# A change to a kernel

A Trainium2 kernel in Tile for eight cores. Each change is traced through the code before it is run; then its result is given, and at the end why.

## The inputs

From the reference program:

~~~python
kernel_name = 'mk_prb_d1_jaxref_r8_77c25b'
~~~

The reference program's inputs, by name, type and shape, before any split over the cores:

~~~text
L0_attn_source: bfloat16 [32, 256, 128]
L0_attn_Wq: bfloat16 [16, 128, 64]
L0_attn_bq: bfloat16 [16, 64]
L0_attn_Wk: bfloat16 [16, 128, 64]
L0_attn_bk: bfloat16 [16, 64]
L0_attn_Wv: bfloat16 [16, 128, 64]
L0_attn_bv: bfloat16 [16, 64]
L0_attn_Wc: bfloat16 [1024, 128]
L0_attn_bc: bfloat16 [128]
L0_ffn_gate_w: bfloat16 [8, 128]
L0_ffn_gate_b: bfloat16 [8]
L0_ffn_w1: bfloat16 [8, 256, 128]
L0_ffn_b1: bfloat16 [8, 256]
L0_ffn_w3: bfloat16 [8, 256, 128]
L0_ffn_b3: bfloat16 [8, 256]
L0_ffn_w2: bfloat16 [8, 128, 128]
L0_ffn_b2: bfloat16 [8, 128]
L0_ffn_sw1: bfloat16 [256, 128]
L0_ffn_sb1: bfloat16 [256]
L0_ffn_sw3: bfloat16 [256, 128]
L0_ffn_sb3: bfloat16 [256]
L0_ffn_sw2: bfloat16 [128, 128]
L0_ffn_sb2: bfloat16 [128]
~~~

## The kernel

This version passes the check below. Lines that stand in the diff are not repeated here, as marked.

~~~python
from concourse import bass, mybir
# ... lines 2 to 7 stand in the diff
A = mybir.ActivationFunctionType
Op = mybir.AluOpType
AX = mybir.AxisListType
ET = mybir.EngineType
# ... lines 12 to 17 stand in the diff
    phys_of = {}
    for phys in range(NODE):
        phys_of[PhysicalAddress.from_phys(phys).to_logical()] = phys
    return phys_of
def kernel(tc, ins, outs):
    nc = tc.nc
    PE, DVE, ACT, POOL, SP = nc.tensor, nc.vector, nc.scalar, nc.gpsimd, nc.sync
    g = {k.replace("L0_attn_", "").replace("L0_ffn_", "f_"): v for k, v in ins.items()}
    out = outs[0]
    with (
        tc.sbuf_pool(name="const", bufs=1) as cp,
        tc.sbuf_pool(name="work", bufs=3) as wp,
        tc.psum_pool(name="accp", bufs=1) as ap_,
        tc.psum_pool(name="ps", bufs=6) as pp,
        tc.tile_pool(name="dram", bufs=1, space=bass.MemoryType.DRAM) as dp,
    ):
        def ps(dt=F32):
            return pp.tile([128, 512 if dt == F32 else 1024], dt, name="ps", tag="ps")
        region = tc.manual_schedule(engines={ET.Pool})
        region.__enter__()
# ... lines 38 to 67 stand in the diff
        for nm in ("w1", "w3"):
            W = cp.tile([128, 9, 2, 128], BF, name=nm + "n")
            SP.dma_start(out=W[:, 0:8], in_=g["f_" + nm][:, :, :].rearrange("e (f two) d -> f e two d", two=2))
            SP.dma_start(out=W[:, 8], in_=g["f_s" + nm][:, :].rearrange("(f two) d -> f two d", two=2))
            b = cp.tile([128, 9, 2], BF, name=nm + "b")
            bn = nm.replace("w", "b")
            with nc.allow_non_contiguous_dma(reason="small"):
                SP.dma_start(out=b[:, 0:8], in_=g["f_" + bn][:, :].rearrange("e (f two) -> f e two", two=2))
                SP.dma_start(out=b[:, 8], in_=g["f_s" + bn][:].rearrange("(f two) -> f two", two=2))
            wn[nm] = (W, b)
        w2n = cp.tile([128, 9, 128], BF, name="w2n")
        SP.dma_start(out=w2n[:, 0:8], in_=g["f_w2"][:, :, :].rearrange("e d f -> d e f"))
        SP.dma_start(out=w2n[:, 8], in_=g["f_sw2"][:, :])
        brow = cp.tile([10, 128], BF, name="brow")
        SP.dma_start(out=brow[0:8], in_=g["f_b2"][:, :])
        SP.dma_start(out=brow[8:9], in_=g["bc"][:].unsqueeze(0))
        SP.dma_start(out=brow[9:10], in_=g["f_sb2"][:].unsqueeze(0))
        I128 = cp.tile([128, 128], BF, name="I128")
# ... lines 86 to 91 stand in the diff
        L2 = cp.tile([128, 2, 64], BF, name="L2")
        POOL.memset(M2[:], 0.0)
        POOL.memset(L1[:], 0.0)
        POOL.memset(L2[:], 0.0)
        for hh in (0, 64):
            h = slice(hh, hh + 64)
            POOL.affine_select(out=M2[h], in_=M2[h], pattern=[[1, 2], [2, 32]], base=0, channel_multiplier=-1,
                               compare_op=Op.is_ge, fill=-1e30)
            POOL.affine_select(out=L1[h], in_=L1[h], pattern=[[1, 2], [2, 64]], base=0, channel_multiplier=-1,
                               compare_op=Op.not_equal, fill=1.0)
            POOL.affine_select(out=L2[h], in_=L2[h], pattern=[[1, 2], [2, 64]], base=-64, channel_multiplier=-1,
                               compare_op=Op.not_equal, fill=1.0)
        POOL.tensor_copy(M1[:], M2[:])
        for hh in (0, 64):
            POOL.memset(M1[hh:hh + 1], -1e30)
            POOL.memset(L1[hh:hh + 1, :, 0:32], 0.0)
            POOL.memset(L1[hh:hh + 1, :, 32:64], 1.0)
        for _ in range(12):
            PE.matmul(ps()[:], lhsT=warm[:, 0:128], rhs=warm[:], start=True, stop=True)
        ioi = cp.tile([128, NH], I32, name="ioi")
        ioh = cp.tile([128, 128], BF, name="ioh")
        io = cp.tile([128, 24], F32, name="io")
        U = cp.tile([128, 128], BF, name="U")
        tri = cp.tile([128, 8, 8], F32, name="tri")
        H8 = cp.tile([128, 8], F32, name="H8")
        Self = cp.tile([128, 128], F32, name="Self")
        pcol = cp.tile([128, 1], I32, name="pcol")
        pf = cp.tile([128, 1], F32, name="pf")
        def dispatch_consts():
            POOL.iota(ioi[:], pattern=[[1, NH]], base=0, channel_multiplier=0)
            POOL.tensor_copy(io[:], ioi[:, 0:24])
            POOL.tensor_copy(ioh[:], ioi[:, 0:128])
            POOL.memset(U[:], 1.0)
            POOL.affine_select(out=U[:], in_=U[:], pattern=[[1, 128]], base=0, channel_multiplier=-1, compare_op=Op.is_gt, fill=0.0)
            POOL.memset(tri[:], 1.0)
            POOL.affine_select(out=tri[:], in_=tri[:], pattern=[[1, 8], [-1, 8]], base=0, channel_multiplier=0, compare_op=Op.is_gt, fill=0.0)
            POOL.memset(H8[:], 1.0)
            POOL.affine_select(out=H8[:], in_=H8[:], pattern=[[-16, 8]], base=0, channel_multiplier=1, compare_op=Op.is_ge, fill=0.0)
# ... lines 130 to 135 stand in the diff
            pmf = cp.tile([128, 1], F32, name="pmf")
            DVE.tensor_copy(pmf[:], pm[:])
            DVE.tensor_scalar(Self[:].rearrange("p (r l) -> p r l", l=16), io[:, 0:16].unsqueeze(1).to_broadcast([128, 8, 16]),
                              pmf[:], None, Op.is_equal)
        acc = ap_.tile([128, 8, 128], F32, name="acc")
        st = cp.tile([128, 8, 6], F32, name="st")
        mv = cp.tile([128, 8, 2], F32, name="mv")
        rstd = cp.tile([128, 8], F32, name="rstd")
        Xt = X[:].rearrange("p b i d -> p (b i) d")
        xnA = cp.tile([128, 8, 128], BF, name="xnA")
        cw = cp.tile([128, 8, 10], BF, name="cw")
        cwT = cp.tile([10, 8, 128], BF, name="cwT")
# ... lines 148 to 153 stand in the diff
            return ap.to_broadcast([128, 8, 8])
        def gate():
            gT = cp.tile([128, 9], BF, name="gT")
            xT = cp.tile([128, 8, 128], BF, name="xT")
            pt = ps(BF)
            for t in range(8):
                PE.transpose(pt[:, t * 128:(t + 1) * 128], Xt[:, t], I128[:])
            ACT.copy(xT[:].rearrange("d t p -> d (t p)"), pt[:])
            pt = ps(BF)
            PE.transpose(pt[:, 0:8], gwn[:], I128[0:8, 0:8])
            DVE.memset(gT[:, 8:9], 1.0)
            DVE.tensor_copy(gT[:, 0:8], pt[:, 0:8])
            pg = acc[:, 0:2].rearrange("p t d -> p (t d)")
            for t in range(8):
                PE.matmul(pg[:, t * 9:(t + 1) * 9], lhsT=xT[:, t], rhs=gT[:], start=True, stop=True)
            PE.matmul(pg[:, 128:136], lhsT=warm[:, 0:128], rhs=gT[:, 0:8], start=True, stop=True)
            yield
            lg = cp.tile([128, 8, 8], F32, name="lg")
            csum = cp.tile([128, 8], F32, name="csum")
            DVE.tensor_copy(csum[:], pg[:, 128:136])
            mc = cp.tile([128, 8, 8], F32, name="mc")
            DVE.tensor_tensor(mc[:], bc8(mv[:, :, 0:1]), bc8(csum[:].unsqueeze(1)), Op.mult)
            DVE.tensor_tensor(lg[:], pg[:, 0:72].rearrange("p (t e) -> p t e", e=9)[:, :, 0:8], mc[:], Op.subtract)
            DVE.tensor_tensor(lg[:], lg[:], bc8(rstd[:].unsqueeze(2)), Op.mult)
            m8 = cp.tile([128, 8], F32, name="m8")
            DVE.reduce_max(m8[:], lg[:], axis=AX.X)
            DVE.tensor_tensor(lg[:], lg[:], bc8(m8[:].unsqueeze(2)), Op.subtract)
            ex = cp.tile([128, 8, 8], F32, name="ex")
            ACT.activation(ex[:], lg[:], A.Exp)
            yield
            s8 = cp.tile([128, 8], F32, name="s8")
            DVE.reduce_sum(s8[:], ex[:], axis=AX.X)
            DVE.reciprocal(s8[:], s8[:])
            DVE.tensor_tensor(ex[:], ex[:], bc8(s8[:].unsqueeze(2)), Op.mult)
            bia = cp.tile([128, 8, 8], F32, name="bia")
            DVE.tensor_tensor(bia[:], ex[:], bc8(gbB[:].unsqueeze(1)), Op.add)
            top = cp.tile([128, 8, 8], F32, name="top")
            ti = cp.tile([128, 8, 8], U32, name="ti")
            for t in range(8):
                DVE.max(top[:, t], bia[:, t])
            for t in range(8):
                DVE.max_index(ti[:, t], top[:, t], bia[:, t])
            tf = cp.tile([128, 8, 2], F32, name="tf")
            DVE.tensor_copy(tf[:], ti[:, :, 0:2])
            oh = cp.tile([128, 2, 8, 8], F32, name="oh")
            for c in range(2):
                DVE.tensor_tensor(oh[:, c], bc8(tf[:, :, c:c + 1]), bc8(io[:, 0:8].unsqueeze(1)), Op.is_equal)
            mkb = cp.tile([128, 9, 8], BF, name="mkb")
            DVE.memset(mkb[:, 8], 0.0)
            DVE.tensor_tensor(mkb[:, 0:8], oh[:, 0], oh[:, 1], Op.add)
            yield
            pk = ps()
            PE.matmul(pk[:, 0:72], lhsT=U[:], rhs=mkb[:].rearrange("p t e -> p (t e)"), start=True, stop=False)
            for d in range(1, 9):
                PE.matmul(pk[:, 8 * d:72], lhsT=warm[:, 0:128], rhs=mkb[:, 0:9 - d].rearrange("p t e -> p (t e)"), start=False, stop=(d == 8))
            tmp = cp.tile([128, 2, 8, 8], F32, name="tmp")
            cwc = cp.tile([128, 2, 8], F32, name="cwc")
            exB = ex[:].unsqueeze(1).to_broadcast([128, 2, 8, 8])
            DVE.tensor_tensor(tmp[:], oh[:], exB, Op.mult)
            DVE.reduce_sum(cwc[:], tmp[:], axis=AX.X)
            DVE.memset(cw[:], 1.0)
            DVE.tensor_tensor(cw[:, :, 0:8], ex[:], mkb[:, 0:8], Op.mult)
            pkS = cp.tile([128, 72], F32, name="pkS")
            DVE.tensor_copy(pkS[:], pk[:, 0:72])
            nbi = cp.tile([128, 8], I32, name="nbi")
            DVE.tensor_scalar(nbi[:], pkS[:, 64:72], 127.0, None, Op.add)
            DVE.tensor_scalar(nbi[:], nbi[:], 7, None, Op.logical_shift_right)
            nbf = cp.tile([128, 8], F32, name="nbf")
            DVE.tensor_copy(nbf[:], nbi[:])
            t88 = cp.tile([128, 8, 8], F32, name="t88")
            base = cp.tile([128, 8], F32, name="base")
            DVE.tensor_tensor(t88[:], tri[:], bc8(nbf[:].unsqueeze(1)), Op.mult)
            DVE.reduce_sum(base[:], t88[:], axis=AX.X)
            incl = cp.tile([128, 8], F32, name="incl")
            DVE.tensor_tensor(incl[:], base[:], nbf[:], Op.add)
            bcmp = cp.tile([1, 24, 8], F32, name="bcmp")
            DVE.tensor_tensor(bcmp[:], incl[0:1].unsqueeze(1).to_broadcast([1, 24, 8]), io[0:1].unsqueeze(2).to_broadcast([1, 24, 8]), Op.is_le)
            bef = cp.tile([1, 24], F32, name="bef")
            DVE.reduce_sum(bef[:], bcmp[:], axis=AX.X)
            DVE.tensor_scalar(blk[:], bef[:], 7.0, None, Op.min)
            base128 = cp.tile([128, 8], F32, name="base128")
            DVE.tensor_scalar(base128[:], base[:], 128.0, None, Op.mult)
            pos = cp.tile([128, 8, 8], F32, name="pos")
            DVE.tensor_tensor(pos[:], pkS[:, 0:64].rearrange("p (t e) -> p t e", e=8), bc8(base128[:].unsqueeze(1)), Op.add)
            DVE.tensor_tensor(tmp[:], oh[:], pos[:].unsqueeze(1).to_broadcast([128, 2, 8, 8]), Op.mult)
            slot = cp.tile([128, 2, 8], F32, name="slot")
            DVE.reduce_sum(slot[:], tmp[:], axis=AX.X)
            si = cp.tile([128, 2, 16], I32, name="si")
            sif = si[:].rearrange("p a x -> p (a x)")
            DVE.tensor_copy(sif[:, 0:16], slot[:].rearrange("p c t -> p (c t)"))
            DVE.tensor_scalar(sif[:, 16:32], sif[:, 0:16], 7, None, Op.logical_shift_right)
            DVE.tensor_scalar(sif[:, 0:16], sif[:, 0:16], 127, None, Op.bitwise_and)
            lohi = cp.tile([128, 2, 16], BF, name="lohi")
            DVE.tensor_copy(lohi[:], si[:])
            LO = cp.tile([128, 16, 128], BF, name="LO")
            VAL = cp.tile([128, 16, 4, 24], BF, name="VAL")
            for q in range(2):
                DVE.tensor_tensor(LO[:, 8 * q:8 * q + 8], lohi[:, 0, 8 * q:8 * q + 8].unsqueeze(2).to_broadcast([128, 8, 128]),
                                  ioh[:].unsqueeze(1).to_broadcast([128, 8, 128]), Op.is_equal)
            one = VAL[:, :, 2]
            DVE.tensor_tensor(one, lohi[:, 1].unsqueeze(2).to_broadcast([128, 16, 24]), io[:].unsqueeze(1).to_broadcast([128, 16, 24]), Op.is_equal)
            DVE.tensor_scalar(VAL[:, :, 0], one, pf[:], None, Op.mult)
            DVE.tensor_tensor(VAL[:, :, 1], one, io[:, 0:16].unsqueeze(2).to_broadcast([128, 16, 24]), Op.mult)
            DVE.tensor_tensor(VAL[:, :, 3], one, cwc[:].rearrange("p c t -> p (c t)").unsqueeze(2).to_broadcast([128, 16, 24]), Op.mult)
            yield
            pi = ps()
            for q in range(16):
                PE.matmul(pi[:, 0:96], lhsT=LO[:, q], rhs=VAL[:, q].rearrange("p v b -> p (v b)"), start=(q == 0), stop=(q == 15))
            DVE.tensor_copy(tab[:].rearrange("p v b -> p (v b)"), pi[:, 0:96])
            sel_const()
            v1i = cp.tile([128, 24], I32, name="v1i")
            DVE.tensor_copy(v1i[:], tab[:, 1])
# ... lines 266 to 272 stand in the diff
            yield
            pj = ps()
            PE.matmul(pj[:, 0:NH], lhsT=Self[:], rhs=R8[:].rearrange("p x h -> p (x h)"), start=True, stop=True)
            DVE.tensor_copy(tokidx[:], pj[:, 0:NH])
            rowf = cp.tile([128, 24], F32, name="rowf")
            DVE.scalar_tensor_tensor(rowf[:], tab[:, 0], 16.0, tab[:, 1], Op.mult, Op.add)
            inv = cp.tile([128, 24], F32, name="inv")
            DVE.tensor_scalar(inv[:], tab[:, 2], -4096.0, 4096.0, Op.mult, Op.add)
            DVE.tensor_tensor(rowu[:], rowf[:], inv[:], Op.add)
            for q in range(3):
                POOL.indirect_copy(xs[:, 1008 * q:1008 * q + 1020], xnA[:].rearrange("d t p -> d (t p)"), tokidx[:, 63 * q:63 * q + 64],
                                   i_know_this_is_slow=True)
            yield
            pt = ps(BF)
            for t in range(8):
                PE.transpose(pt[0:10, t * 128:(t + 1) * 128], cw[:, t], I128[:])
            DVE.tensor_copy(cwT[:].rearrange("e t p -> e (t p)"), pt[0:10])
            yield
# ... lines 291 to 351 stand in the diff
                w //= 2
                t = wp.tile([128, n, w], F32, name="tr%d" % w)
                POOL.tensor_tensor(t[:], cur[:, :, 0:w], cur[:, :, w:2 * w], Op.add)
                cur = t[:]
            pend.append((dst, cur))
        pend = []
        def scores_0(p):
            E0 = wp.tile([128, 2, 4, 256], BF, name="E0", bufs=2)
# ... lines 360 to 367 stand in the diff
                                       accum_out=sums[:, p, 2 * hb + k, 0, h:h + 1])
        def scores_1(p):
# ... lines 370 to 377 stand in the diff
        def recips(p):
            while pend:
                dst, cur = pend.pop(0)
                DVE.reduce_sum(dst, cur, axis=AX.X)
            DVE.reciprocal(rec[:, p], sums[:, p])
        Vs = {}
        def values(p):
            V = wp.tile([128, 4, 2, 2, 64], BF, name="V")
            Vs[p] = V
            for hb in range(2):
                t = ps()
                for b in range(2):
                    for kt in range(2):
                        o = (2 * b + kt) * 128
                        PE.matmul(t[:, o:o + 128], lhsT=xnJ[:, 2 * hb + b, kt].rearrange("d i q -> d (i q)"),
                                  rhs=Wt["Wv"][:, 2 * p:2 * p + 2], start=True, stop=True)
                DVE.tensor_tensor(V[:, 2 * hb:2 * hb + 2].rearrange("k b t h d -> k (b t h) d"), t[:].rearrange("k (x d) -> k x d", d=64),
                                  rec[:, p, 2 * hb:2 * hb + 2].rearrange("k b t h -> k (b t h)").unsqueeze(2).to_broadcast([128, 8, 64]), Op.mult)
        def av(p):
            E0, E1 = Es[p]
            HT = wp.tile([128, 4, 2, 128], BF, name="HT", bufs=2)
            HTs[p] = HT
            for hb in range(2):
# ... lines 401 to 418 stand in the diff
                    PE.matmul(acc[:, 2 * b + i], lhsT=HTs[p][:, b, i], rhs=Wc[:, p], start=False, stop=False, skip_group_check=True)
        wT = cp.tile([128, 9, 5, 128], BF, name="wT")
        def prep_sub(k, e0, e1):
            W, b = wn[("w1", "w3")[k]]
            Wv_ = W[:, e0:e1].rearrange("f e two d -> f (e two) d")
            n = 2 * (e1 - e0)
            POOL.tensor_tensor(Wv_[:, :, 0:127], Wv_[:, :, 0:127], Wv_[:, :, 127:128].to_broadcast([128, n, 127]), Op.subtract)
            POOL.tensor_copy(Wv_[:, :, 127], b[:, e0:e1].rearrange("f e two -> f (e two)"))
        def prep_tr(e):
            pt = ps(BF)
            for k in range(2):
                PE.transpose(pt[:, k * 128:(k + 1) * 128], wn["w1"][0][:, e, k], I128[:])
                PE.transpose(pt[:, (2 + k) * 128:(3 + k) * 128], wn["w3"][0][:, e, k], I128[:])
            PE.transpose(pt[:, 512:640], w2n[:, e], I128[:])
            ACT.copy(wT[:, e].rearrange("d k f -> d (k f)"), pt[:, 0:640])
        Wb = cp.tile([128, NB, 5, 128], BF, name="Wb")
        def wload_blocks():
            for b in range(NB):
                e = nc.values_load(blk[0:1, b:b + 1], engines=[ET.SP], min_val=0, max_val=7)
                SP.dma_start(out=Wb[:, b].unsqueeze(1), in_=wT[:, bass.ds(e, 1)])
        xnPf = xnA[:].rearrange("d t p -> d (t p)")
# ... lines 440 to 497 stand in the diff
                                            in_offset=None, bounds_check=2047, oob_is_err=False)
# ... lines 499 to 534 stand in the diff
                scores_0(p + 1)
            if p == 0:
                next(gt)
# ... lines 538 to 588 stand in the diff
                for arm in tc.SwitchCoreId(ENG, n=128):
                    rank = arm.logical % 8
                    to = PhysicalAddress.from_phys(phys_of[arm.logical - rank], node_id=arm.node_id_4)
                    m = fab.reachable_engines(arm.pa.rid, int(arm.pa.se_id), to.rid, int(to.se_id))
                    n_eng = bin(m).count("1")
                    if rank == 0:
                        if c == 1:
                            cc.wait_entry_barrier(synchronizes=[R[:]])
                            for k in range(2):
                                cc.wait_inc(cc.sems[k], 3 * 16 + 4 * 8, acquire=[R[:]])
                            for r in range(1, 8):
                                SP.dma_start(out=out[4 * r:4 * r + 4].rearrange("b (p i) d -> p b i d", i=2),
                                             in_=R[:, r].rearrange("p (b i d) -> p b i d", b=4, i=2))
                            SP.dma_start(out=out[0:4].rearrange("b (p i) d -> p b i d", i=2),
                                         in_=Y[:].rearrange("p (b i d) -> p b i d", b=4, i=2))
                    else:
                        assert n_eng == (16 if rank < 4 else 8)
# ... lines 606 to 611 stand in the diff
~~~

## The check

Each version is built for the chip and then run in the instruction-level simulator with its race detector on. The run must end, and the outputs must be finite and agree with the reference within bounds. A version can fail by a data race, a semaphore race, a deadlock, NaN or inf, wrong values, a read of memory that it has not written, or a refusal by the build. The simulator fills memory that was never written with NaN and refuses most reads of bytes that still belong to an earlier tile. Tile gives a tile its slot at its first write; tiles of one tag take their slots in the order in which the code first writes them, while other ready work may be reordered; a deadlock over slots is found when the kernel is built.

## Change 1, to the kernel above

~~~diff
--- before.py
+++ after.py
@@ -2,6 +2,7 @@
 from concourse.libnrt import PhysicalAddress, fabric_of
 F32 = mybir.dt.float32
 BF = mybir.dt.bfloat16
+I16 = mybir.dt.int16
 I32 = mybir.dt.int32
 U32 = mybir.dt.uint32
 U16 = mybir.dt.uint16
@@ -12,6 +13,7 @@
 NODE = 128
 NB = 23
 NH = 192
+NS = 4
 def input_shard_spec():
     return {"L0_attn_source": (("core_a", "core_b", "hbm"), None, None)}
 def _targets():
@@ -38,30 +40,34 @@
         epst = cp.tile([128, 1], F32, name="epst")
         DVE.memset(epst[:], 1e-5)
         scr = cp.tile([128, 1], F32, name="scr")
+        sd = cp.tile([128, 8], F32, name="sd")
+        ACT.activation(scr[:], epst[:], A.Sqrt)
         warm = cp.tile([128, 512], BF, name="warm")
         DVE.memset(warm[:], 1.0)
         X = cp.tile([128, 4, 2, 128], BF, name="X")
         Xsrc = g["source"][:, :, :].rearrange("b (p i) d -> p b i d", i=2)
-        Wt = {w: cp.tile([128, 16, 64], BF, name=w + "s") for w in ("Wq", "Wk", "Wv")}
-        bkn = cp.tile([8, 128], BF, name="bkn")
+        Wr = {w: cp.tile([128, 16, 64], BF, name=w + "r") for w in ("Wk", "Wq", "Wv")}
+        Wt = {w: cp.tile([128, 16, 64], BF, name=w + "t") for w in ("Wk", "Wq", "Wv")}
+        br = {}
+        def wload(w, hh):
+            SP.dma_start(out=Wr[w][:, 8 * hh:8 * hh + 8], in_=g[w][8 * hh:8 * hh + 8].rearrange("h d k -> d h k"))
+        def bload(w):
+            br[w] = cp.tile([1, 16, 64], BF, name="b" + w)
+            ACT.dma_start(out=br[w][:], in_=g["b" + w[1]][:, :].unsqueeze(0))
         SP.dma_start(out=X[:, 0:2], in_=Xsrc[:, 0:2])
         ACT.dma_start(out=X[:, 2:4], in_=Xsrc[:, 2:4])
+        wload("Wk", 0)
+        bload("Wk")
+        wload("Wq", 0)
         gwn = cp.tile([8, 128], BF, name="gwn")
         ACT.dma_start(out=gwn[:], in_=g["f_gate_w"][:, :])
         gbB = cp.tile([128, 8], BF, name="gbB")
         ACT.dma_start(out=gbB[:], in_=g["f_gate_b"][:].partition_broadcast(128))
-        ACT.activation(scr[:], epst[:], A.Sqrt)
-        def wload(w, hh):
-            SP.dma_start(out=Wt[w][:, 8 * hh:8 * hh + 8], in_=g[w][8 * hh:8 * hh + 8].rearrange("h d k -> d h k"))
-        wload("Wk", 0)
-        wload("Wq", 0)
-        SP.dma_start(out=bkn[:], in_=g["bk"][:, :].rearrange("(p a) k -> p (a k)", a=2))
-        SP.dma_start(out=Wt["Wv"][0:127], in_=g["Wv"][:, 0:127, :].rearrange("h d k -> d h k"))
-        SP.dma_start(out=Wt["Wv"][127:128], in_=g["bv"][:, :].unsqueeze(0))
-        WvB = cp.tile([128, 16, 64], BF, name="WvB")
-        SP.dma_start(out=WvB[:], in_=g["Wv"][:, 127, :].partition_broadcast(128))
+        bload("Wv")
+        wload("Wv", 0)
         wload("Wk", 1)
         wload("Wq", 1)
+        wload("Wv", 1)
         Wc = cp.tile([128, 8, 128], BF, name="Wcs")
         SP.dma_start(out=Wc[:], in_=g["Wc"][:, :].rearrange("(p q) d -> q p d", q=128))
         wn = {}
@@ -86,6 +92,12 @@
         POOL.memset(I128[:], 1.0)
         POOL.affine_select(out=I128[:], in_=I128[:], pattern=[[1, 128]], base=0, channel_multiplier=-1,
                            compare_op=Op.is_equal, fill=0.0)
+        Wd = cp.tile([128, 128], BF, name="Wd")
+        POOL.affine_select(out=Wd[:], in_=I128[:], pattern=[[0, 128]], base=127, channel_multiplier=-1, compare_op=Op.is_gt, fill=-1.0)
+        POOL.memset(Wd[:, 127:128], 0.0)
+        e127 = cp.tile([1, 128], BF, name="e127")
+        POOL.memset(e127[:], 0.0)
+        POOL.memset(e127[:, 127:128], 1.0)
         M1 = cp.tile([128, 2, 32], BF, name="M1")
         M2 = cp.tile([128, 2, 32], BF, name="M2")
         L1 = cp.tile([128, 2, 64], BF, name="L1")
@@ -130,6 +142,10 @@
             POOL.affine_select(out=H8[:], in_=H8[:], pattern=[[16, 8]], base=15, channel_multiplier=-1, compare_op=Op.is_ge, fill=0.0)
             POOL.iota(pcol[:], pattern=[[0, 1]], base=0, channel_multiplier=1)
             POOL.tensor_copy(pf[:], pcol[:])
+        iot = cp.tile([128, 1024], I16, name="iot")
+        zero = cp.tile([128, 256], BF, name="zero")
+        def late_consts():
+            POOL.iota(iot[:], pattern=[[1, 1024]], base=0, channel_multiplier=0)
         def sel_const():
             pm = cp.tile([128, 1], I32, name="pm")
             DVE.tensor_scalar(pm[:], pcol[:], 15, None, Op.bitwise_and)
@@ -148,6 +164,7 @@
         blk = cp.tile([1, 24], I32, name="blk")
         tokidx = cp.tile([128, NH], U16, name="tokidx")
         xs = cp.tile([128, 16 * NH], BF, name="xs")
+        tok = cp.tile([128, 24], F32, name="tok")
         tab = cp.tile([128, 4, 24], F32, name="tab")
         rowu = cp.tile([128, 24], U32, name="rowu")
         def bc8(ap):
@@ -266,7 +283,6 @@
             DVE.tensor_scalar(v1i[:], v1i[:], 7, None, Op.bitwise_and)
             v1f = cp.tile([128, 24], F32, name="v1f")
             DVE.tensor_copy(v1f[:], v1i[:])
-            tok = cp.tile([128, 24], F32, name="tok")
             DVE.scalar_tensor_tensor(tok[:], v1f[:], 128.0, tab[:, 0], Op.mult, Op.add)
             R8 = cp.tile([128, 24, 8], F32, name="R8")
             DVE.tensor_tensor(R8[:], tok[:].unsqueeze(2).to_broadcast([128, 24, 8]), H8[:].unsqueeze(1).to_broadcast([128, 24, 8]), Op.mult)
@@ -291,61 +307,71 @@
             for t in range(8):
                 PE.matmul(acc[:, t], lhsT=cwT[:, t], rhs=brow[:], start=False, stop=False, skip_group_check=True)
         xn = cp.tile([128, 8, 128], BF, name="xn")
-        xnT = cp.tile([128, 8, 128], BF, name="xnT")
         xnJ = cp.tile([128, 4, 2, 2, 64], BF, name="xnJ")
-        for t in range(8):
-            DVE.bn_stats(st[:, t], Xt[:, t])
-        gt = gate()
-        next(gt)
-        for t in range(8):
-            DVE.bn_aggr(mv[:, t], st[:, t])
-        ACT.activation(rstd[:], mv[:, :, 1], A.Sqrt, bias=epst[:])
-        DVE.reciprocal(rstd[:], rstd[:])
-        ACT.activation(scr[:], epst[:], A.Exp)
-        for hb in range(2):
-            for t in range(4 * hb, 4 * hb + 4):
+        def norm(hb):
+            T = range(4 * hb, 4 * hb + 4)
+            for t in T:
+                DVE.bn_stats(st[:, t], Xt[:, t])
+            for t in T:
+                DVE.bn_aggr(mv[:, t], st[:, t])
+            r = rstd[:, 4 * hb:4 * hb + 4]
+            ACT.activation(sd[:, 4 * hb:4 * hb + 4], mv[:, 4 * hb:4 * hb + 4, 1], A.Sqrt, bias=epst[:])
+            DVE.reciprocal(r, sd[:, 4 * hb:4 * hb + 4])
+            for t in T:
                 DVE.tensor_scalar(xn[:, t], Xt[:, t], mv[:, t, 0:1], rstd[:, t:t + 1], Op.subtract, Op.mult)
+            DVE.memset(xn[:, 4 * hb:4 * hb + 4, 127:128], 1.0)
+        def xtrans(hb):
             pt = ps(BF)
             for t in range(4):
                 PE.transpose(pt[:, t * 128:(t + 1) * 128], xn[:, 4 * hb + t], I128[:])
-            d = xnT[:, 4 * hb:4 * hb + 4].rearrange("d t p -> d (t p)")
-            if hb:
-                DVE.tensor_copy(d, pt[:, 0:512])
-            else:
-                ACT.copy(d, pt[:, 0:512])
-        bkT = cp.tile([128, 8], F32, name="bkT")
-        pt = ps(BF)
-        PE.transpose(pt[:, 0:8], bkn[:], I128[0:8, 0:8])
-        DVE.tensor_copy(bkT[:], pt[:, 0:8])
+            DVE.tensor_copy(xnJ[:, 2 * hb:2 * hb + 2].rearrange("d b j i q -> d b i j q"),
+                            pt[:, 0:512].rearrange("d (b i j q) -> d b i j q", b=2, i=2, j=2))
+        def wprep(w, hh):
+            t = ps()
+            PE.matmul(t[:], lhsT=Wd[:], rhs=Wr[w][:, 8 * hh:8 * hh + 8], start=True, stop=(w == "Wq"))
+            if w != "Wq":
+                PE.matmul(t[:], lhsT=e127[:], rhs=br[w][:, 8 * hh:8 * hh + 8], start=False, stop=True)
+            ACT.copy(Wt[w][:, 8 * hh:8 * hh + 8].rearrange("d h k -> d (h k)"), t[:])
+        norm(0)
+        wprep("Wk", 0)
+        wprep("Wq", 0)
+        xtrans(0)
+        norm(1)
+        ACT.activation(scr[:], sd[:, 7:8], A.Exp)
+        xtrans(1)
+        gt = gate()
         def seed():
             for hb in range(2):
                 PE.matmul(acc[:, 4 * hb:4 * hb + 4], lhsT=I128[:], rhs=X[:, 2 * hb:2 * hb + 2], start=True, stop=False,
                           skip_group_check=True)
         QTs, KTs, Es, HTs = {}, {}, {}, {}
+        xnJf = xnJ[:].rearrange("d b j i q -> d (b j i q)")
         def kproj(p):
             KTs[p] = wp.tile([128, 4, 2, 2, 64], BF, name="KT", bufs=2)
             for hb in range(2):
                 t = ps()
-                PE.matmul(t[:], lhsT=Wt["Wk"][:, 2 * p:2 * p + 2], rhs=xnT[:, 4 * hb:4 * hb + 4], start=True, stop=True)
-                DVE.tensor_scalar(KTs[p][:, 2 * hb:2 * hb + 2].rearrange("d b j i q -> d b i j q"),
-                                  t[:].rearrange("d (b i j q) -> d b i j q", b=2, i=2, j=2), bkT[:, p:p + 1], None, Op.add)
+                PE.matmul(t[:], lhsT=Wt["Wk"][:, 2 * p:2 * p + 2], rhs=xnJf[:, 512 * hb:512 * hb + 512], start=True, stop=True)
+                DVE.tensor_copy(KTs[p][:, 2 * hb:2 * hb + 2].rearrange("d b j i q -> d (b j i q)"), t[:])
         def qproj(p):
-            QTs[p] = wp.tile([128, 4, 2, 128], BF, name="QT", bufs=2)
+            QTs[p] = wp.tile([128, 4, 2, 2, 64], BF, name="QT", bufs=2)
             for hb in range(2):
                 t = ps()
-                PE.matmul(t[:], lhsT=Wt["Wq"][:, 2 * p:2 * p + 2], rhs=xnT[:, 4 * hb:4 * hb + 4], start=True, stop=True)
-                ACT.copy(QTs[p][:, 2 * hb:2 * hb + 2].rearrange("d b i q -> d (b i q)"), t[:])
+                PE.matmul(t[:], lhsT=Wt["Wq"][:, 2 * p:2 * p + 2], rhs=xnJf[:, 512 * hb:512 * hb + 512], start=True, stop=True)
+                ACT.copy(QTs[p][:, 2 * hb:2 * hb + 2].rearrange("d b j i q -> d (b j i q)"), t[:])
         sums = cp.tile([128, 8, 4, 2, 2], F32, name="sums")
         rec = cp.tile([128, 8, 4, 2, 2], F32, name="rec")
-        def scores_j(p, kt, b, ds_):
-            ds_ = [d.rearrange("k (i w) -> k i w", i=2) for d in ds_]
+        def scores(p, kt, bs, banks):
+            nb, w = len(bs), 256 - 128 * kt
+            ds_ = [u[:, 0:nb * w].rearrange("k (b w) -> k b w", b=nb) for u in banks]
             lh = [slice(0, 64), slice(64, 128)]
-            for d, h in zip(ds_, lh):
-                PE.matmul(d, lhsT=KTs[p][h, b, kt].rearrange("d i q -> d (i q)"), rhs=QTs[p][h, b, :, 64 * kt:128], start=True, stop=False)
-            for d, h in zip(ds_, lh):
-                PE.matmul(d[:, :, 0:32], lhsT=L1[h].rearrange("d i q -> d (i q)"), rhs=M1[h], start=False, stop=False)
-            for d, h in zip(ds_, lh):
-                PE.matmul(d[:, :, 32:64], lhsT=L2[h].rearrange("d i q -> d (i q)"), rhs=M2[h], start=False, stop=True)
+            for k, b in enumerate(bs):
+                for d, h in zip(ds_, lh):
+                    PE.matmul(d[:, k], lhsT=KTs[p][h, b, kt].rearrange("d i q -> d (i q)"),
+                              rhs=QTs[p][h, b, kt:2].rearrange("d j i q -> d (j i q)"), start=True, stop=False, skip_group_check=True)
+            for o, L, M in ((0, L1, M1), (32, L2, M2)):
+                for d, h in zip(ds_, lh):
+                    PE.matmul(d[:, :, 0:128].rearrange("k b (i q) -> k b i q", i=2)[:, :, :, o:o + 32], lhsT=L[h].rearrange("d i q -> d (i q)"),
+                              rhs=M[h].unsqueeze(1).to_broadcast([64, nb, 2, 32]), start=False, stop=True, skip_group_check=True)
         def tree(src, n, w, dst):
             cur = src
             while w > 32:
@@ -360,8 +386,7 @@
             Es[p] = [E0]
             for hb in range(2):
                 t = (ps(), ps())
-                for k in range(2):
-                    scores_j(p, 0, 2 * hb + k, [u[:, 256 * k:256 * k + 256] for u in t])
+                scores(p, 0, (2 * hb, 2 * hb + 1), t)
                 for h in range(2):
                     for k in range(2):
                         ACT.activation(E0[:, h, 2 * hb + k], t[h][:, 256 * k:256 * k + 256], A.Exp, scale=0.125,
@@ -370,8 +395,7 @@
             E1 = wp.tile([128, 2, 4, 128], BF, name="E1")
             Es[p].append(E1)
             t = (ps(), ps())
-            for b in range(4):
-                scores_j(p, 1, b, [u[:, 128 * b:128 * b + 128] for u in t])
+            scores(p, 1, range(4), t)
             for h in range(2):
                 ACT.activation(E1[:, h].rearrange("k b q -> k (b q)"), t[h][:], A.Exp, scale=0.125)
                 tree(E1[:, h], 4, 128, sums[:, p, :, 1, h])
@@ -401,18 +425,13 @@
                 t = ps()
                 for k in range(2):
                     b = 2 * hb + k
-                    d = t[:, 256 * k:256 * k + 256].rearrange("k (i q) -> k i q", i=2)
+                    d = t[:, 256 * k:256 * k + 256]
                     for h in range(2):
-                        PE.matmul(d[64 * h:64 * h + 64], lhsT=Vs[p][:, b, 0, h], rhs=E0[:, h, b].rearrange("k (i q) -> k i q", i=2),
-                                  start=True, stop=False)
+                        PE.matmul(d[64 * h:64 * h + 64], lhsT=Vs[p][:, b, 0, h], rhs=E0[:, h, b], start=True, stop=False)
                     for h in range(2):
-                        PE.matmul(d[64 * h:64 * h + 64, :, 64:128], lhsT=Vs[p][:, b, 1, h],
-                                  rhs=E1[:, h, b].rearrange("k (i q) -> k i q", i=2), start=False, stop=True)
-                d = HT[:, 2 * hb:2 * hb + 2].rearrange("d b i q -> d (b i q)")
-                if hb == 0 and p % 2:
-                    ACT.copy(d, t[:])
-                else:
-                    DVE.tensor_copy(d, t[:])
+                        PE.matmul(d[64 * h:64 * h + 64, 128:256], lhsT=Vs[p][:, b, 1, h], rhs=E1[:, h, b], start=False, stop=True)
+                d = HT[:, 2 * hb:2 * hb + 2].rearrange("d b i (j q) -> d b j i q", j=2)
+                DVE.tensor_copy(d, t[:].rearrange("d (b j i q) -> d b j i q", b=2, j=2, i=2))
         def project(p):
             for b in range(4):
                 for i in range(2):
@@ -440,58 +459,67 @@
         Y = cp.tile([128, 1024], BF, name="Y")
         R = cp.tile([128, 8, 1024], BF, name="R")
         yd = dp.tile([2048, 128], BF, name="yd")
+        SP.dma_start(out=yd[:, :].rearrange("(p x c) d -> p x (c d)", x=8, c=2), in_=zero[:].unsqueeze(1).to_broadcast([128, 8, 256]))
+        OH = cp.tile([128, NB - 4 * NS, 8, 128], BF, name="OH")
         scatters = []
         def blocks(u):
             return range(4 * u, min(4 * u + 4, NB)) if u < 6 else range(4)
-        H = {}
-        def up(u):
+        def unit(u):
             n = 128 * len(blocks(u))
-            hs, cps = {}, {}
-            for k in (3, 2, 0, 1):
-                hs[k] = ps()
+            def mm(k):
+                t = ps()
                 if u < 6:
                     for i, b in enumerate(blocks(u)):
-                        PE.matmul(hs[k][:, 128 * i:128 * i + 128], lhsT=Wb[:, b, k], rhs=xs[:, 128 * b:128 * b + 128], start=True, stop=True)
+                        PE.matmul(t[:, 128 * i:128 * i + 128], lhsT=Wb[:, b, k], rhs=xs[:, 128 * b:128 * b + 128], start=True, stop=True)
                 else:
-                    PE.matmul(hs[k][:], lhsT=wT[:, 8, k], rhs=xnPf[:, (u - 6) * 512:(u - 5) * 512], start=True, stop=True)
-                if k != 1:
-                    cps[k] = wp.tile([128, 512], BF, name="h%d" % k)
-                    ACT.copy(cps[k][:, 0:n], hs[k][:, 0:n])
-            l_ = wp.tile([128, 512], BF, name="l")
-            l = l_[:, 0:n]
-            u__ = wp.tile([128, 512], BF, name="u")
-            u_ = u__[:, 0:n]
-            DVE.tensor_tensor(u_, cps[0][:, 0:n], cps[2][:, 0:n], Op.mult)
+                    PE.matmul(t[:], lhsT=wT[:, 8, k], rhs=xnPf[:, (u - 6) * 512:(u - 5) * 512], start=True, stop=True)
+                return t[:, 0:n]
+            def tl(nm, **k):
+                return wp.tile([128, 512], BF, name=nm, **k)[:, 0:n]
+            h = [mm(0), mm(2)]
+            c = [tl("h0", bufs=2), tl("h2", bufs=2)]
+            for k in range(2):
+                ACT.copy(c[k], h[k])
+            u_ = tl("u")
+            DVE.tensor_tensor(u_, c[0], c[1], Op.mult)
             DVE.tensor_scalar(u_, u_, 7.0, None, Op.min)
-            DVE.tensor_tensor(l, hs[1][:, 0:n], cps[3][:, 0:n], Op.mult)
+            th = tl("th")
+            ACT.activation(th, u_, A.Tanh, scale=0.851)
+            yield
+            h1, h3 = mm(1), mm(3)
+            c3 = tl("h3", bufs=2)
+            ACT.copy(c3, h3)
+            l = tl("l")
+            DVE.tensor_tensor(l, h1, c3, Op.mult)
             DVE.tensor_scalar(l, l, -7.0, 1.0, Op.max, Op.add)
-            DVE.tensor_scalar(l, l, 8.0, None, Op.min)
-            H[u] = (u_, l, n)
-        def tanh(u):
-            u_, l, n = H[u]
-            th = wp.tile([128, 512], BF, name="th")
-            ACT.activation(th[:, 0:n], u_, A.Tanh, scale=0.851)
-            H[u] += (th,)
-        def gated(u):
-            u_, l, n, th_ = H[u]
-            th = th_[:, 0:n]
-            DVE.tensor_scalar(th, th, 0.5, 0.5, Op.mult, Op.add)
-            DVE.tensor_tensor(th, th, u_, Op.mult)
-            a = wp.tile([128, 512], BF, name="a")
-            DVE.tensor_tensor(a[:, 0:n], th, l, Op.mult)
-            H[u] = a
-        def down(u):
-            a = H[u]
+            DVE.tensor_scalar(l, l, 8.0, 0.5, Op.min, Op.mult)
+            yield
+            v = tl("v")
+            w = tl("w")
+            DVE.tensor_tensor(v, u_, l, Op.mult)
+            DVE.tensor_tensor(w, v, th, Op.mult)
+            yield
             if u >= 6:
                 for k in range(4):
-                    PE.matmul(acc[:, 4 * (u - 6) + k], lhsT=a[:, k * 128:(k + 1) * 128], rhs=wT[:, 8, 4], start=False, stop=False, skip_group_check=True)
+                    for a in (v, w):
+                        PE.matmul(acc[:, 4 * (u - 6) + k], lhsT=a[:, k * 128:(k + 1) * 128], rhs=wT[:, 8, 4], start=False, stop=False, skip_group_check=True)
                 return
             t = ps()
             yS = wp.tile([128, 4, 128], BF, name="yS")
             m = len(blocks(u))
             for i, b in enumerate(blocks(u)):
-                PE.matmul(t[:, 128 * i:128 * i + 128], lhsT=a[:, 128 * i:128 * i + 128], rhs=Wb[:, b, 4], start=True, stop=True)
-            DVE.tensor_tensor(yS[:, 0:m], t[:, 0:128 * m].rearrange("s (b d) -> s b d", d=128),
+                for a in (v, w):
+                    PE.matmul(t[:, 128 * i:128 * i + 128], lhsT=a[:, 128 * i:128 * i + 128], rhs=Wb[:, b, 4], start=(a is v), stop=(a is w))
+            if u >= NS:
+                ACT.copy(yS[:, 0:m].rearrange("s b d -> s (b d)"), t[:, 0:n])
+                for c in range(2):
+                    for i, b in enumerate(blocks(u)):
+                        for k in range(4 * c, 4 * c + 4):
+                            PE.matmul(acc[:, k], lhsT=OH[:, b - 4 * NS, k], rhs=yS[:, i], start=False, stop=(b == NB - 1), skip_group_check=True)
+                    if u == 5:
+                        yield
+                return
+            DVE.tensor_tensor(yS[:, 0:m], t[:, 0:n].rearrange("s (b d) -> s b d", d=128),
                               tab[:, 3, 4 * u:4 * u + m].unsqueeze(2).to_broadcast([128, m, 128]), Op.mult)
             for i, b in enumerate(blocks(u)):
                 x = POOL.indirect_dma_start(out=yd[:, :], out_offset=bass.IndirectOffsetOnAxis(ap=rowu[:, b:b + 1], axis=0), in_=yS[:, i],
@@ -499,36 +527,26 @@
                 for y in scatters:
                     tc.declare_no_dep(x.ins, y.ins, reason="each slot has a row of its own")
                 scatters.append(x)
-        def experts():
-            for s_ in range(9):
-                if s_ >= 1:
-                    tanh(s_ - 1)
-                    gated(s_ - 1)
-                if s_ < 8:
-                    up(s_)
-                    yield
-                if s_ >= 1:
-                    down(s_ - 1)
-                    yield
+        def onehot(b):
+            DVE.tensor_scalar(OH[:, b - 4 * NS].rearrange("s t p -> s (t p)"), iot[:], tok[:, b:b + 1], tab[:, 3, b:b + 1], Op.is_equal, Op.mult)
         kproj(0)
         qproj(0)
+        scores_0(0)
         next(gt)
-        scores_0(0)
-        DVE.memset(xn[:, :, 127:128], 1.0)
-        pt = ps(BF)
-        for t in range(8):
-            PE.transpose(pt[:, t * 128:(t + 1) * 128], xn[:, t], I128[:])
-        for hb in range(2):
-            DVE.tensor_copy(xnJ[:, 2 * hb:2 * hb + 2].rearrange("d b j i q -> d b i j q"),
-                            pt[:, 512 * hb:512 * hb + 512].rearrange("d (b i j q) -> d b i j q", b=2, i=2, j=2))
+        next(gt)
+        wprep("Wv", 0)
         dispatch_consts()
-        next(gt)
-        POOL.tensor_sub(Wt["Wv"][0:127], Wt["Wv"][0:127], WvB[0:127])
         kproj(1)
         scores_1(0)
         qproj(1)
         seed()
-        ffn = experts()
+        next(gt)
+        POOL.memset(zero[:], 0.0)
+        pending = [unit(u) for u in (6, 7, 0, 1, 2, 3, 4, 5)]
+        def ffn(n):
+            for _ in range(n):
+                while pending and next(pending[0], "end") == "end":
+                    pending.pop(0)
         for p in range(8):
             recips(p)
             if p < 7:
@@ -538,51 +556,57 @@
             values(p)
             if p > 0:
                 project(p - 1)
+            if p == 1:
+                for w in ("Wk", "Wq", "Wv"):
+                    wprep(w, 1)
             if p == 3:
                 next(gt)
-            if p == 5:
+            if p == 4:
                 next(gt, None)
-            if p > 4:
-                next(ffn)
+            if p > 2:
+                ffn(2)
             if p < 6:
                 kproj(p + 2)
             if p < 7:
                 scores_1(p + 1)
+            if p < 3:
+                prep_sub(0, 6 - 3 * p, 9 - 3 * p)
+                prep_sub(1, 6 - 3 * p, 9 - 3 * p)
             if p == 0:
                 for i in range(2):
                     POOL.tensor_copy(xnA[:].rearrange("d (b i) (j q) -> d b i j q", i=2, j=2)[:, :, i], xnJ[:, :, :, i])
-            if p < 3:
-                prep_sub(0, 3 * p, 3 * p + 3)
-                prep_sub(1, 3 * p, 3 * p + 3)
+            if p == 3:
+                late_consts()
             av(p)
             if p < 6:
                 qproj(p + 2)
             if 1 <= p < 4:
-                for e in range(3 * p - 3, 3 * p):
+                for e in range(9 - 3 * p, 12 - 3 * p):
                     prep_tr(e)
             if p == 2:
                 next(gt)
             if p == 3:
                 wload_blocks()
-            if p == 4:
                 next(gt, None)
-            if p > 4:
-                next(ffn)
-                next(ffn)
+            if p > 2:
+                ffn(2)
+            if p > 5:
+                for b in range(4 * NS, NB)[p - 6::2]:
+                    onehot(b)
         project(7)
-        next(gt, None)
-        for _ in ffn:
-            pass
-        region.__exit__(None, None, None)
+        while len(pending) > 1:
+            ffn(1)
         Yt = cp.tile([128, 2, 8, 128], BF, name="Yt")
         SP.dma_start(out=Yt[:].rearrange("p c t d -> p (c t) d"), in_=yd[:, :].rearrange("(p x) d -> p x d", x=16))
-        def combine(c):
+        ffn(3)
+        for c in range(2):
             for k in range(2):
-                PE.matmul(acc[:, 4 * c:4 * c + 4], lhsT=I128[:], rhs=Yt[:, k, 4 * c:4 * c + 4], start=False, stop=(k == 1), skip_group_check=True)
+                PE.matmul(acc[:, 4 * c:4 * c + 4], lhsT=I128[:], rhs=Yt[:, k, 4 * c:4 * c + 4], start=False, stop=False, skip_group_check=True)
+        ffn(1)
+        region.__exit__(None, None, None)
         phys_of = _targets()
         fab = fabric_of(nc.trn_type)
         ENG = [ET.Pool, ET.SP]
-        combine(0)
         DVE.tensor_copy(Y[:, 0:512], acc[:, 0:4].rearrange("p t d -> p (t d)"))
         with tc.collective(replica_groups=[list(range(8))], shared_outs=[R[:]], sems=2) as cc:
             def send(c):
@@ -606,6 +630,6 @@
                         cc.remote_dma(R[:, rank, 512 * c:512 * c + 512], Y[:, 512 * c:512 * c + 512], remote_sem=cc.sems[c],
                                       pid=to.pnc, routing_id=to.rid, dma_engine_mask=m)
             send(0)
-            combine(1)
+            ffn(1)
             ACT.copy(Y[:, 512:1024], acc[:, 4:8].rearrange("p t d -> p (t d)"))
             send(1)
~~~

### Trace

1. Inventory by hunk.
 - Names: `I16` and `NS = 4` are added.
 - Loads: raw weights go to `Wr`, biases to `br`, prepared weights to `Wt`; `bkn` and `WvB` go.
 - Constants: `Wd` and `e127` on Pool; new tiles `iot` and `zero`; `late_consts` writes `iot`; `tok` moves out of `gate()`.
 - Norm and projection: `norm`, `xtrans` feed `xnJ`, `wprep` feeds `Wt`; `xnT` and `bkT` go.
 - Scores: `scores` works on several batches at a time in `ps` banks.
 - `av`: the query order becomes (j, i, q).
 - Expert output: `yd` is filled from `zero`; `OH` is added; `unit` replaces `up`/`tanh`/`gated`/`down`.
 - Main loop: `ffn(n)` drives `pending`; `POOL.memset(zero[:], 0.0)` is added.
 - Tail: `Yt` load, combine into `acc`, final `ffn` calls.

2. Weight preparation. `Wd` comes from `I128` with `base=127, channel_multiplier=-1, compare_op=Op.is_gt, fill=-1.0`. The predicate is 127 - p > 0, so rows 0..126 keep the identity and row 127 becomes -1. Column 127 is then zeroed. The product gives W[m] - W[127] for m < 127 and 0 for m = 127. `e127` adds the bias in row 127 for `Wk` and `Wv`. Since `xn[..., 127:128]` is 1.0 and a normalised row sums to zero, x[127] is minus the sum of the others, so the algebra holds. Dropping the query-independent bias for `Wq` matches the old code, which loaded no `bq`. Pool writes SBUF only, and ACT evacuates a [128, 512] fp32 bank. `wprep(w, 1)` at p = 1 comes before `kproj(4)`, `qproj(4)` and `values(4)`, the first users of heads 8..15; `kproj(p + 2)` at p = 1 makes index 3, heads 6 and 7. This closes.

3. Norm order. `norm(0)` needs `X[:, 0:2]`, `epst` and `st`, all written earlier. `sd` is written by the two Sqrt activations before `ACT.activation(scr[:], sd[:, 7:8], A.Exp)`. `gate()` now starts after `rstd` and `mv` are complete. Its first part uses `Xt`, `I128`, `gwn` and `warm`. Nothing is read early here.

4. Scores in one bank. For kt = 0, nb = 2 and w = 256, so two batches fill 512 columns. For kt = 1, nb = 4 and w = 128, again 512. Question: does a second `start=True` in the same bank ruin the first batch? The second batch's start clears the written bits over the whole bank, as the Trainium skill's PSUM page states, so batch 0's columns have clear bits when the mask matmul arrives with `start=False`; they would be overwritten, not added to. That page also says any matmul write sets the bits of its columns.

5. Testing step 4 by hand: batch 0 writes columns 0..255 and sets them. Batch 1 clears the bank's bits and sets 256..511. The L1/M1 matmul then covers columns 0..31 and 64..95 of each batch. In batch 0 those bits are clear, so the data is replaced by the mask alone. The old `scores_j` finished one batch's masks before the next batch's start, so it never hit this. On the chip's rule the diagonal block's scores of batch 0 lose Q·K. In the kt = 1 case batches 0..2 lose theirs. The values would be finite but wrong, provided the builder's `start` maps straight to the bank-wide clear. The passing code offers a check: `pg` writes eight `start=True` groups into one bank but nothing accumulates afterwards, so it does not contradict this. In `av`, k = 1 starts only after k = 0 has finished. This is a real value fault under that mapping, reached wherever the simulator follows the bank rule.

6. `unit` and the yields. Each unit yields three times. Calls `ffn(2)` twice for p = 3..7 make 20: units 6, 7, 0, 1, 2, 3 use 18 and unit 4 has two. The `while` loop gives unit 4 its third yield, then finishes it and gives unit 5 its first. `ffn(3)` takes unit 5 to the yield after c = 0. The next `ffn(1)` issues c = 1, and the last one only ends the generator. So both halves of `acc` get all blocks before their copies.

7. One-hot path. `iot` is written at p = 3. `onehot` runs at p = 6 for b = 16, 18, 20, 22 and at p = 7 for 17, 19, 21. Unit 4's read of `OH` comes after the loop. `tok` and `tab` are written in the gate part issued before p = 3's expert calls. An empty slot has `tab[:, 3]` = 0 and adds nothing. This closes.

8. The fill of `yd`. The new line is `SP.dma_start(out=yd[:, :].rearrange(...), in_=zero[:].unsqueeze(1).to_broadcast([128, 8, 256]))`. Shapes agree: 128 · 8 · 2 rows of 128. Who writes `zero` first? It is created by `zero = cp.tile([128, 256], BF, name="zero")`. `late_consts` writes only `iot`. The only write is `POOL.memset(zero[:], 0.0)`, standing after `seed()` and a `next(gt)`. The fill stands at kernel-body level just after `yd = dp.tile(...)`, before `kproj(0)` is called; it is not inside a function.

9. So in trace order the DMA reads `zero` before any write. Tile's tracking makes the later memset wait for the DMA (write after read), never the reverse. The tile gets its slot only at its first write, so the read meets a tile with no bytes of its own. Whatever the handling, the 256 columns per partition have never been written. This holds on every schedule and every core.

10. Consequence if it ran on: `yd` rows not scattered by units 0..3 (those whose pairs fall in blocks 16..22) would hold NaN, and `Yt` would carry it into `acc`. The scatter rows themselves depend on the fill only as write after write on `yd`.

11. Weighing. The read of `zero` before its memset is certain and stands at the start of the program, ahead of the scores fault of step 5, which shows only at comparison. The forecast is a read of memory never written, with NaN or a refusal at build as the nearest other names for the same fault.

Verdict before the run: it reads memory that it has not written, or goes out of bounds (chance of passing: 4 in 100).

### Result

The version read memory that it had not written, or went out of bounds.

~~~text
concourse.bass_interp.WorkerFailure: Worker process crashed during simulation: 1 (exit code 1), 2 (exit code 1), 3 (exit code 1), 4 (exit code 1), 5 (exit code 1), 6 (exit code 1), 7 (exit code 1), 8 (exit code 1)
Worker 1 raised RuntimeError: Attempt to read data for sbuf tensor zero_238 (id: 45) accessed memory that's uninitialized
(The other workers' errors are in this exception's `raised`, and on stderr.)
~~~

## Trying a fix

Steps 8 and 9 hold: `zero_238`, read uninitialized on worker 1, is `zero`, which the `yd` fill reads before its only memset. The memset moves beside its tile. Also mended: step 5's repeated `start=True`, and `gate()`, resumed seven times for seven yields, so its `cwT` matmuls never run.

~~~diff
--- before.py
+++ after.py
@@ -145,4 +145,5 @@
         iot = cp.tile([128, 1024], I16, name="iot")
         zero = cp.tile([128, 256], BF, name="zero")
+        POOL.memset(zero[:], 0.0)
         def late_consts():
             POOL.iota(iot[:], pattern=[[1, 1024]], base=0, channel_multiplier=0)
@@ -368,5 +369,5 @@
                 for d, h in zip(ds_, lh):
                     PE.matmul(d[:, k], lhsT=KTs[p][h, b, kt].rearrange("d i q -> d (i q)"),
-                              rhs=QTs[p][h, b, kt:2].rearrange("d j i q -> d (j i q)"), start=True, stop=False, skip_group_check=True)
+                              rhs=QTs[p][h, b, kt:2].rearrange("d j i q -> d (j i q)"), start=(k == 0), stop=False, skip_group_check=True)
             for o, L, M in ((0, L1, M1), (32, L2, M2)):
                 for d, h in zip(ds_, lh):
@@ -542,5 +543,4 @@
         seed()
         next(gt)
-        POOL.memset(zero[:], 0.0)
         pending = [unit(u) for u in (6, 7, 0, 1, 2, 3, 4, 5)]
         def ffn(n):
@@ -562,5 +562,5 @@
             if p == 3:
                 next(gt)
-            if p == 4:
+            if p in (4, 5):
                 next(gt, None)
             if p > 2:
~~~

The fill now follows its source's memset. `start=(k == 0)` clears each score bank once; later batches overwrite clear bits and the masks add. This needs the bank-wide clear and PE queue order. The eighth resume, at p = 5, adds the `brow` terms after `seed()` and before the final copies. No tile is added. The main risk is another value fault or race in the expert path that the early stop hid. Chance of passing: 77 in 100.

The patched version was refused by the build.

~~~text
(IndirectCopy: I-1029)Source Kernel "test_kernel:timed_kernel"File "kernel.py",line 300 [INTERNAL_ERROR] [NCC_IXCG864] ISA check failed - Please open a support ticket at https:/issues/new. You may also be able to obtain more information using the 'XLA_IR_DEBUG' and 'XLA_HLO_DEBUG' environment variables.
~~~

### A second try, on top of the first

The new message reports no uninitialized read, but it is a build refusal, so it confirms none of the first try's mends. It names `IndirectCopy` I-1029 at line 300. Counted through both patches, that is the `POOL.indirect_copy` from `xnA` into `xs`. It names neither the call nor the failing field. Counts, dtypes and slices are those of the passing kernel; what the change can alter is tile placement, so an address-dependent condition is likely, not shown. The calls read `tokidx` from columns 0, 63 and 126, bytes 0, 126 and 252: the middle start is only 2-byte aligned. Starts at 0, 48, 96 and 128 give multiples of 32 bytes in both `tokidx` and `xs`. The counts 64 and 1020 stay, and the 2944 columns of 23 blocks are covered without a hole.

~~~diff
--- before.py
+++ after.py
@@ -297,6 +297,6 @@
             DVE.tensor_scalar(inv[:], tab[:, 2], -4096.0, 4096.0, Op.mult, Op.add)
             DVE.tensor_tensor(rowu[:], rowf[:], inv[:], Op.add)
-            for q in range(3):
-                POOL.indirect_copy(xs[:, 1008 * q:1008 * q + 1020], xnA[:].rearrange("d t p -> d (t p)"), tokidx[:, 63 * q:63 * q + 64],
+            for q in (0, 48, 96, 128):
+                POOL.indirect_copy(xs[:, 16 * q:16 * q + 1020], xnA[:].rearrange("d t p -> d (t p)"), tokidx[:, q:q + 64],
                                    i_know_this_is_slow=True)
             yield
~~~

The four calls write columns 0 to 1019, 768 to 1787, 1536 to 2555 and 2048 to 3067, each overlap with the same values. `tokidx` is read to column 191, its last. If the refused field depends on slice offsets, this closes it; if it rests on the address of `xnA` or on something else, the refusal stays. The diagnosis is weak, and the value mends are unconfirmed. Chance of passing: 22 in 100.

The patched version passed the check.

The patched version passed: the build takes the four `indirect_copy` calls, and the outputs agree with the reference; it was not run on a chip. Moving the memset cures the read of `zero`. The refused field was never named, so alignment as its cause is unproven. The fourth copy is extra Pool work and widens the overlaps. `start=(k == 0)` was not tested alone. The first try miscounted `gate()`: with the unchanged `next(gt)` under `if p == 0:`, the changed kernel already resumes it eight times for seven yields, and the eighth, at p = 4, issues the `cwT` matmuls. The resume that the patch adds at p = 5 meets a finished generator and does nothing.

## Why change 1 failed

The rule is the check's own: a version fails by reading memory it has not written. Tile takes its dependences from program order, so it could only hold the memset behind the fill. The kernel before the change had neither `zero` nor a fill: every block's rows were scattered into `yd`, so nothing had to be written there first.

A chip would be harmed too: the DMA would copy whatever lay in `zero`'s bytes into all 2048 rows of `yd`. Only units 0 to 3 scatter over them, so rows of pairs in blocks 16 to 22 would keep those bytes, and `Yt` carries them into `acc`. Their values on a chip were not run.

The later refusal gives no rule. The same three copies had passed the build in the kernel before the change, so their slices alone are not illegal.

The trace in hindsight. Steps 8 and 9 decided it.

Step 3, "`epst` and `st`, all written earlier": `st` is only created earlier; `norm(0)` writes its half by `bn_stats` before `bn_aggr` reads it.

Step 5, "eight `start=True` groups into one bank": nine, since `pg[:, 128:136]` also starts.

Step 6, "Each unit yields three times": unit 5 yields five times, its `if u == 5` yield following both values of `c`; the step's own tail order agrees with five.

Step 9, "a tile with no bytes of its own": the message names an allocated tensor whose bytes were uninitialized.

The trace counts the yields of `unit` but not those of `gate()`. These give no fault: the eight resumes are three before the loop, one each at p = 0 and p = 2, two at p = 3 and one at p = 4.

The second fault of steps 4 and 5 was not run alone. By the Trainium skill's PSUM page it is real on the chip, since each later start clears the bank's bits. The patched version does not have it: `start=(k == 0)` leaves one start per bank.

To carry over. When a change moves a constant's memset later or adds a reader of it, compare the place where the reading line executes in program order with the memset's, counting body-level lines among function definitions as executed at once. When it moves the calls that resume a generator, count them, those in unchanged lines included, against its yields plus one.
